# A change to a kernel

A Trainium2 kernel in raw Bass. Each change is traced through the code before it is run; then its result is given, and at the end why.

## The inputs

From the reference program:

~~~python
kernel_name = 'mk_prb_d1_jaxref_r8_bd2c1e'
~~~

The reference program's inputs, by name, type and shape:

~~~text
L0_attn_resid_stream: float32 [8, 256, 128]
L0_attn_attn_mask: int32 [2, 256]
L0_attn_W_q: float32 [16, 128, 64]
L0_attn_W_k: float32 [16, 128, 64]
L0_attn_W_v: float32 [16, 128, 64]
L0_attn_W_o: float32 [16, 64, 128]
L0_attn_b_q: float32 [16, 64]
L0_attn_b_k: float32 [16, 64]
L0_attn_b_v: float32 [16, 64]
L0_attn_b_o: float32 [128]
L0_attn_ln_w: float32 [128]
L0_attn_ln_b: float32 [128]
L0_ffn_W1: float32 [512, 128]
L0_ffn_b1: float32 [512]
L0_ffn_W2: float32 [128, 512]
L0_ffn_b2: float32 [128]
~~~

## The kernel

This version passes the check below. Parts that the changes do not touch are left out, as marked.

~~~python
import numpy as np
import concourse.bass as bass
from concourse import mybir
from contextlib import ExitStack
F32 = mybir.dt.float32
F32R = mybir.dt.float32r
ACT = mybir.ActivationFunctionType
ALU = mybir.AluOpType
AX = mybir.AxisListType
P = 128
B, S, D = 8, 256, 128
H, E = 16, 64
FF = 512
EPS = 1e-5
PAIRS = H // 2
TILES = S // P
NT = B * TILES
# ... lines 18 to 37 stand in the diff
    out = []
    for b in range(-1, B + 1):
        n = 0
        for i in range(PAIRS):
            for kind, index, off in UNITS[i]:
                if 0 <= b + off < B:
                    out.append((b, i, kind, index, b + off, n % 2))
                n += 1
    return out
ALL = all_units()
WHERE = {(u[2], u[3], u[4]): n for n, u in enumerate(ALL)}
# ... lines 49 to 53 left out
def same_bank_before(n):
    return next((m for m in range(n - 1, -1, -1) if ALL[m][5] == ALL[n][5]), None)
COPIES_PER_BATCH = {w: sum(COPIER[k] == w for u in UNITS for k, _, _ in u) for w in ("act", "dve")}
def attention_ffn_kernel(nc, resid, attn_mask, w_q, w_k, w_v, w_o, b_q, b_k, b_v, b_o, ln_w, ln_b,
                         w1, b1, w2, b2, out):
    ctx = ExitStack()
    with ctx:
        def sb(name, shape, dt=F32):
            return ctx.enter_context(nc.sbuf_tensor(name, shape, dt))
        def sem(name):
            return ctx.enter_context(nc.semaphore(name))
        ident = sb("ident", [P, P])
        ones = sb("ones", [P, P])
        tri = sb("tri", [P, 2, P])
        wq_raw = sb("wq_raw", [P, H * E])
        wk_raw = sb("wk_raw", [P, H * E])
        wv_raw = sb("wv_raw", [P, H * E])
        raw = {"q": wq_raw, "k": wk_raw, "v": wv_raw}
        whi = {n: sb(f"w{n}_hi", [P, H * E], F32R) for n in "qkv"}
        wlo = {n: sb(f"w{n}_lo", [P, H * E], F32R) for n in "qkv"}
        wo = sb("wo", [P, PAIRS, D])
        w1_raw = sb("w1_raw", [P, FC, D])
        w2_raw = sb("w2_raw", [D, FF])
        w_abs = sb("w_abs", [P, FF])
        w_below = sb("w_below", [P, FF])
        w1_tern = sb("w1_tern", [P, FC, D])
        w2_tern = sb("w2_tern", [D, FF])
        w1T = sb("w1T", [D, FC, P], F32R)
        w2T = sb("w2T", [P, FC, D])
        abs_sum = sb("abs_sum", [P, 2])
        thr = sb("thr", [P, 2])
        nthr = sb("nthr", [P, 2])
        NVEC = 2 * PAIRS + 2 + FC
        vec_rows = sb("vec_rows", [NVEC, P])
        vecs = sb("vecs", [P, NVEC])
        BQ, BK, LW, LB, B1 = 0, PAIRS, 2 * PAIRS, 2 * PAIRS + 1, 2 * PAIRS + 2
        bv_all = sb("bv_all", [P, H * E])
        bo_all = sb("bo_all", [P, D])
        b2_all = sb("b2_all", [P, D])
# ... lines 93 to 106 stand in the diff
        xnT_lo = sb("xnT_lo", [D, S], F32R)
        x2T = sb("x2T", [D, S])
        x2T_hi = sb("x2T_hi", [D, S], F32R)
        x2T_lo = sb("x2T_lo", [D, S], F32R)
        qT = sb("qT", [P, PAIRS, S])
        kT = sb("kT", [P, PAIRS, S])
        v = sb("v", [P, TILES, H * E])
        hT = sb("hT", [P, FC, S])
        zT = sb("zT", [P, PAIRS, S])
        out_sb = sb("out_sb", [P, TILES, D])
        W = S + P
        prob = sb("prob", [P, NP_BUF, 2, W])
        pT_wide = sb("pT_wide", [P, NPT_BUF, 2, S])
        pT_narrow = sb("pT_narrow", [P, NPT_BUF, 2, P])
        row_max = sb("row_max", [P, NP_BUF, 4])
        neg_max = sb("neg_max", [P, NP_BUF, 4])
        row_sum = sb("row_sum", [P, NP_BUF, 4])
        inv_sum = sb("inv_sum", [P, NP_BUF, 4])
        s_ps = ctx.enter_context(nc.psum_tensor("s_ps", [P, 2, 2, 512], F32))
        ptw_ps = ctx.enter_context(nc.psum_tensor("ptw_ps", [P, 2, S], F32))
        ptn_ps = ctx.enter_context(nc.psum_tensor("ptn_ps", [P, 512], F32))
        m_ps = [ctx.enter_context(nc.psum_tensor(f"m_ps{n}", [P, 512], F32)) for n in range(2)]
        x_in = [sem("x_in0"), sem("x_in1")]
        w_in = {n: sem(f"w{n}_in") for n in "qkv"}
        wo_in = sem("wo_in")
        w12_in = sem("w12_in")
        vec_in = sem("vec_in")
        bias_in = sem("bias_in")
        consts = sem("consts")
        pool_chain = sem("pool_chain")
        dve_chain = sem("dve_chain")
        act_chain = sem("act_chain")
# ... lines 139 to 145 stand in the diff
        abs_total = sem("abs_total")
        tern_ready = sem("tern_ready")
        w1T_ready = sem("w1T_ready")
        w2T_ready = sem("w2T_ready")
        ffn_w_ready = sem("ffn_w_ready")
        res_ready = sem("res_ready")
        norm_ready = sem("norm_ready")
        scores_ready = sem("scores_ready")
        max_ready = sem("max_ready")
        exp_done = sem("exp_done")
        inv_ready = sem("inv_ready")
        prob_ready = sem("prob_ready")
        ptw_ready = sem("ptw_ready")
        ptn_ready = sem("ptn_ready")
        ptw_copied = sem("ptw_copied")
        ptn_copied = sem("ptn_copied")
        units_ready = sem("units_ready")
        act_copied = sem("act_copied")
        dve_copied = sem("dve_copied")
# ... lines 165 to 170 stand in the diff
        out_done = sem("out_done")
        def at(b, rep, value, per_batch):
            return value if isinstance(b, int) else b * per_batch + (value - rep * per_batch)
        def wait(eng, s, b, rep, value, per_batch):
            if value > 0:
                eng.wait_ge(s, at(b, rep, value, per_batch))
        def wait_slot(eng, s, b, rep, slot):
            wait(eng, s, b, rep, PAIRS * rep + slot + 1, PAIRS)
        def wait_unit(eng, b, rep, n):
            wait(eng, units_ready, b, rep, units_done(n), PER_BATCH)
        def wait_copy(eng, b, rep, n):
            who, value = copies_done(n)
            wait(eng, copied[who], b, rep, value, COPIES_PER_BATCH[who])
        def slot_units(rep, i):
            return [(n, u) for n, u in enumerate(ALL) if u[0] == rep and u[1] == i]
        def batches(eng, body):
            for b in range(-1, REGULAR):
                body(b, b)
            with eng.Fori(REGULAR, B - 1) as b:
                body(b, REGULAR)
            body(B - 1, B - 1)
# ... lines 192 to 199 stand in the diff
            x_v = resid.rearrange("b (t p) d -> p (b t) d", p=P)
            sp.dma_start(x_all[:, 0:TILES, :], x_v[:, 0:TILES, :]).then_inc(x_in[0], 16)
# ... lines 202 to 210 stand in the diff
                    return
                wait_copy(sp, b, rep, WHERE["o", 1, rep - 1])
                sp.dma_start(out_v[b - 1], out_sb[:, :, :]).then_inc(out_done, 16)
            batches(sp, body)
            sp.wait_ge(out_done, 16 * B)
        @block.gpsimd
        def _(pool):
# ... lines 218 to 251 stand in the diff
            act.dma_start(vec_rows[BQ:BQ + PAIRS, :], b_q.rearrange("(p two) e -> p (two e)", two=2)).then_inc(vec_in, 16)
            act.dma_start(vec_rows[BK:BK + PAIRS, :], b_k.rearrange("(p two) e -> p (two e)", two=2)).then_inc(vec_in, 16)
# ... lines 254 to 278 stand in the diff
                if kind in "qk":
                    wait_unit(act, b, rep, n)
                    dst, col = (qT, BQ + index) if kind == "q" else (kT, BK + index)
                    nc.scalar.activation(dst[:, index, :], m[:, 0:S], ACT.Identity,
                                         bias=vecs[:, col:col + 1]).then_inc(act_copied, 1)
                elif kind == "f":
                    wait_unit(act, b, rep, n)
                    nc.scalar.activation(hT[:, index, :], m[:, 0:S], ACT.Relu,
                                         bias=vecs[:, B1 + index:B1 + index + 1]).then_inc(act_copied, 1)
                elif kind == "x" and index == "n":
                    wait_unit(act, b, rep, n)
                    nc.scalar.activation(xnT_hi[:, :], m[:, 0:S], ACT.Copy).then_inc(xnhi_ready, 1)
                elif kind == "x":
# ... lines 292 to 328 stand in the diff
                    act.wait_ge(w2T_ready, 1)
# ... lines 330 to 337 stand in the diff
            count = [0]
            def link(ins):
# ... lines 340 to 376 stand in the diff
                                        ALU.subtract).then_inc(w_lo_done, 1)
            def ternary(w, dst, n):
# ... lines 379 to 394 stand in the diff
                    wait(dve, xnhi_ready, b, rep, ub + 1, 1)
                    nc.vector.tensor_tensor(xnT_lo[:, :], m[:, 0:S], xnT_hi[:, :].bitcast(F32), ALU.subtract)\
                        .then_inc(dve_copied, 1)
                elif kind == "x":
                    wait(dve, x2_ready, b, rep, ub + 1, 1)
                    nc.vector.tensor_copy(x2T_hi[:, :], x2T[:, :]).then_inc(x2hi_ready, 1)
                    wait(dve, x2hi_ready, b, rep, ub + 1, 1)
                    nc.vector.tensor_tensor(x2T_lo[:, :], x2T[:, :], x2T_hi[:, :].bitcast(F32), ALU.subtract)\
                        .then_inc(dve_copied, 1)
                elif kind == "z":
                    wait_unit(dve, b, rep, n)
                    nc.vector.tensor_copy(zT[:, index, :], m[:, 0:S]).then_inc(dve_copied, 1)
                elif kind == "o":
                    wait_unit(dve, b, rep, n)
                    if index == 0:
                        wait(dve, out_done, b, rep, 16 * (rep - 1), 16)
                    row = (b - 1) * TILES + index
# ... lines 412 to 456 stand in the diff
            pe.wait_ge(consts, 3)
            pe.wait_ge(vec_in, 16 * 5)
            nc.tensor.transpose(ptn_ps[:, 0:NVEC], vec_rows[:, :], ident[0:NVEC, 0:NVEC]).then_inc(vecs_T, 1)
            def split_product(dst, lhs_hi, lhs_lo, rhs_hi, rhs_lo):
                nc.tensor.matmul(dst, lhs_lo, rhs_hi, start=True, stop=False)
                nc.tensor.matmul(dst, lhs_hi, rhs_lo, start=False, stop=False)
                return nc.tensor.matmul(dst, lhs_hi, rhs_hi, start=False, stop=True)
            def unit(n, u, b, rep):
                _, i, kind, index, ub, bank = u
                m = m_ps[bank]
                before = same_bank_before(n)
                if before is not None:
                    wait_copy(pe, b, rep, before)
# ... lines 470 to 483 stand in the diff
                    nc.tensor.matmul(m[:, 0:S], w1T[:, index, :], xnT_lo[:, :], start=True, stop=False)
                    last = nc.tensor.matmul(m[:, 0:S], w1T[:, index, :], xnT_hi[:, :], start=False, stop=True)
                elif kind == "x":
                    if index == "n":
                        wait(pe, norm_ready, b, rep, ub + 1, 1)
                    src = xn_cur if index == "n" else xh_cur
                    for t in range(TILES):
                        last = nc.tensor.transpose(m[:, t * P:t * P + P], src[:, t, :], ident[:, :])
                elif kind == "o":
                    if rep == 1 and index == 0:
                        pe.wait_ge(wo_in, 16)
                    if index == 0:
                        wait_copy(pe, b, rep, WHERE["f", FC - 1, ub])
                        wait_copy(pe, b, rep, WHERE["z", PAIRS - 1, ub])
                    toks = slice(index * P, index * P + P)
                    for c in range(FC):
                        nc.tensor.matmul(m[:, 0:D], hT[:, c, toks], w2T[:, c, :], start=(c == 0), stop=False)
                    for p in range(PAIRS):
                        last = nc.tensor.matmul(m[:, 0:D], zT[:, p, toks], wo[:, p, :], start=False, stop=(p == PAIRS - 1))
# ... lines 503 to 510 stand in the diff
                        nc.tensor.matmul(m[h * E:h * E + E, 0:S], v[:, 0, cols], pT_wide[:, j, h, :],
                                         start=True, stop=False)
                    for h in range(2):
                        cols = slice((2 * index + h) * E, (2 * index + h) * E + E)
                        last = nc.tensor.matmul(m[h * E:h * E + E, P:S], v[:, 1, cols], pT_narrow[:, j, h, :],
                                                start=False, stop=True)
                last.then_inc(units_ready, 1)
            def scores(b, rep, i):
                wait_copy(pe, b, rep, WHERE["k", i, rep])
                wait_slot(pe, exp_done, b, rep, i - 2)
                for part in range(2):
                    for h in range(2):
                        rows = slice(h * E, h * E + E)
                        bank = s_ps[:, i % 2, h, :]
                        if part == 0:
                            nc.tensor.matmul(bank[:, 0:S], qT[rows, i, P:S], kT[rows, i, :], start=True, stop=True)
                        else:
# ... lines 528 to 559 stand in the diff
                    last.then_inc(w1T_ready, 1)
                    for c in range(FC):
# ... lines 562 to 567 stand in the diff
        "L0_ffn_W1", "L0_ffn_b1", "L0_ffn_W2", "L0_ffn_b2"]
def kernel(**inputs):
    import concourse.bacc as bacc
    from concourse.bass_utils import run_bass_kernel_spmd
    nc = bacc.Bacc("TRN2", target_bir_lowering=False, num_devices=1)
# ... lines 573 to 577 left out
    args.append(nc.dram_tensor("out", (B, S, D), F32, kind="ExternalOutput").ap())
# ... lines 579 to 581 left out
~~~

## The check

Each version is built for the chip and then run in the instruction-level simulator with its race detector on. The run must end, and the outputs must be finite and agree with the reference within bounds. A version can fail by a data race, a semaphore race, a deadlock, NaN or inf, wrong values, a read of memory that it has not written, or a refusal by the build. The simulator fills memory that was never written with NaN and refuses most reads of bytes that still belong to an earlier tile.

## Change 1, to the kernel above

~~~diff
--- before.py
+++ after.py
@@ -18,20 +18,28 @@
 FC = FF // P
 SCALE = E ** -0.5
 MASKED = -3.0e38
-LAG = 2
+LAG_T = 2
+LAG_Z = 3
 NP_BUF = 4
 NPT_BUF = 2
+LN_SLOTS = (0, 2, 4)
+LN_STEPS = 5
 REGULAR = 2
-UNITS = [
-    [("q", 2, 0), ("k", 2, 0), ("v", (0, 1), 0), ("z", 6, -1)],
-    [("q", 3, 0), ("k", 3, 0), ("z", 7, -1)],
-    [("q", 4, 0), ("k", 4, 0), ("o", 0, -1), ("o", 1, -1), ("z", 0, 0)],
-    [("q", 5, 0), ("k", 5, 0), ("v", (1, 0), 0), ("f", 0, 0), ("z", 1, 0)],
-    [("q", 6, 0), ("k", 6, 0), ("v", (1, 1), 0), ("f", 1, 0), ("z", 2, 0)],
-    [("q", 7, 0), ("k", 7, 0), ("f", 2, 0), ("f", 3, 0), ("x", "n", 1), ("x", "h", 1), ("z", 3, 0)],
-    [("q", 0, 1), ("k", 0, 1), ("z", 4, 0)],
-    [("q", 1, 1), ("k", 1, 1), ("v", (0, 0), 1), ("z", 5, 0)],
-]
+def slot_plan(i):
+    pair = (i + 1) % PAIRS
+    late = (i - LAG_Z) % PAIRS
+    ahead = int(i + 1 >= PAIRS)
+    first = {3: [("o", 1, -1)]}.get(i, [])
+    extra = {0: [("v", (0, 0), 0)],
+             1: [("v", (0, 1), 0)],
+             2: [("o", 0, -1)],
+             4: [("v", (1, 0), 0), ("f", 0, 0)],
+             5: [("v", (1, 1), 0), ("f", 1, 0), ("f", 2, 0)],
+             6: [("f", 3, 0), ("x", "n", 1), ("x", "h", 1)]}.get(i, [])
+    return ["scores", ("q", pair, ahead), "turn_wide", ("k", pair, ahead), "turn_narrow",
+            *first, ("z", late, 0 if i >= LAG_Z else -1), *extra]
+PLAN = [slot_plan(i) for i in range(PAIRS)]
+UNITS = [[u for u in steps if not isinstance(u, str)] for steps in PLAN]
 COPIER = {"q": "act", "k": "act", "v": "dve", "f": "act", "x": "dve", "o": "dve", "z": "dve"}
 PER_BATCH = sum(len(u) for u in UNITS)
 def all_units():
@@ -93,14 +101,11 @@
         bias_out = sb("bias_out", [P, D])
         x_all = sb("x_all", [P, NT, D])
         x_res = sb("x_res", [P, NT, D])
-        xn_all = sb("xn_all", [P, NT, D])
-        stats = sb("stats", [P, NT, 6])
-        mv1 = sb("mv1", [P, NT, 2])
-        mv2 = sb("mv2", [P, NT, 2])
-        veps = sb("veps", [P, NT])
-        std = sb("std", [P, NT])
-        r1 = sb("r1", [P, NT])
-        r2 = sb("r2", [P, NT])
+        stats = sb("stats", [P, TILES, 6])
+        mv = [sb(f"mv{n}", [P, TILES, 2]) for n in range(2)]
+        veps = [sb(f"veps{n}", [P, TILES]) for n in range(2)]
+        rstd = [sb(f"rstd{n}", [P, TILES]) for n in range(2)]
+        power = sb("power", [P, TILES])
         xn_cur = sb("xn_cur", [P, TILES, D])
         xh_cur = sb("xh_cur", [P, TILES, D])
         xnT_hi = sb("xnT_hi", [D, S], F32R)
@@ -139,7 +144,8 @@
         w_hi_done = sem("w_hi_done")
         w_lo_done = sem("w_lo_done")
         var_ready = sem("var_ready")
-        std_ready = sem("std_ready")
+        rstd_ready = sem("rstd_ready")
+        ln_step = sem("ln_step")
         vecs_T = sem("vecs_T")
         vecs_ready = sem("vecs_ready")
         abs_ready = sem("abs_ready")
@@ -165,6 +171,7 @@
         copied = {"act": act_copied, "dve": dve_copied}
         xnhi_ready = sem("xnhi_ready")
         x2_ready = sem("x2_ready")
+        wv_lo_done = sem("wv_lo_done")
         x2hi_ready = sem("x2hi_ready")
         masked = sem("masked")
         maxed = sem("maxed")
@@ -192,8 +199,8 @@
             body(B, B)
         def has_scores(rep):
             return 0 <= rep < B
-        def has_tail(rep, i):
-            return 0 <= PAIRS * rep + i - LAG < PAIRS * B
+        def has_pair(rep, i):
+            return 0 <= PAIRS * rep + i < PAIRS * B
         block = ctx.enter_context(nc.Block())
         @block.sync
         def _(sp):
@@ -202,9 +209,15 @@
             for n, w in (("q", w_q), ("k", w_k)):
                 sp.dma_start(raw[n][:, :].rearrange("d (h e) -> d h e", h=H),
                              w.rearrange("h d e -> d h e")).then_inc(w_in[n], 16)
+            sp.dma_start(w1_raw[:, :, :], w1.rearrange("(c p) d -> p c d", p=P)).then_inc(w12_in, 16)
+            sp.dma_start(w2_raw[:, :], w2).then_inc(w12_in, 16)
+            sp.dma_start(wv_raw[:, :].rearrange("d (h e) -> d h e", h=H),
+                         w_v.rearrange("h d e -> d h e")).then_inc(w_in["v"], 16)
             sp.dma_start(x_all[:, TILES:NT, :], x_v[:, TILES:NT, :]).then_inc(x_in[1], 16)
+            sp.dma_start(bv_all[:, :], b_v.rearrange("(a h) e -> a (h e)", a=1).broadcast_to([P, H * E])).then_inc(bias_in, 16)
             sp.dma_start(bo_all[:, :], b_o.rearrange("(a d) -> a d", a=1).broadcast_to([P, D])).then_inc(bias_in, 16)
             sp.dma_start(b2_all[:, :], b2.rearrange("(a d) -> a d", a=1).broadcast_to([P, D])).then_inc(bias_in, 16)
+            sp.dma_start(wo[:, :, :], w_o.rearrange("(p two) e d -> (two e) p d", two=2)).then_inc(wo_in, 16)
             out_v = out.rearrange("b (t p) d -> b p t d", p=P)
             def body(b, rep):
                 if not 1 <= rep:
@@ -218,34 +231,46 @@
             nc.gpsimd.memset(ident[:, :], 0.0).then_inc(pool_chain, 1)
             nc.gpsimd.memset(tri[:, :, :], 0.0).then_inc(pool_chain, 1)
             nc.gpsimd.memset(ones[:, :], 1.0).then_inc(consts, 1)
+            nc.gpsimd.memset(power[:, :], -0.5)
             pool.wait_ge(pool_chain, 2)
             nc.gpsimd.affine_select(out=ident[:, :], in_=ident[:, :], compare_op=ALU.not_equal, fill=1.0,
                                     base=0, pattern=[[-1, P]], channel_multiplier=1).then_inc(consts, 1)
             nc.gpsimd.affine_select(out=tri[:, :, :], in_=tri[:, :, :], compare_op=ALU.is_ge, fill=MASKED,
                                     base=0, pattern=[[0, 2], [-1, P]], channel_multiplier=1).then_inc(consts, 1)
-            pool.wait_ge(bias_in, 32)
-            nc.gpsimd.tensor_tensor(bias_out[:, :], bo_all[:, :], b2_all[:, :], ALU.add).then_inc(pool_chain, 1)
-            pool.wait_ge(pool_chain, 3)
-            for s in x_in:
-                pool.wait_ge(s, 16)
-            for t in range(0, NT, TILES):
-                last = nc.gpsimd.tensor_tensor(x_res[:, t:t + TILES, :], x_all[:, t:t + TILES, :],
-                                               bias_out[:, :].unsqueeze(1).broadcast_to([P, TILES, D]), ALU.add)
-            last.then_inc(res_ready, 1)
+            def inverse_root(n, b, rep, lb):
+                wait(pool, var_ready, b, rep, 2 * lb + n + 1, 2)
+                nc.gpsimd.tensor_tensor(rstd[n][:, :], veps[n][:, :], power[:, :], ALU.pow).then_inc(rstd_ready, 1)
             def body(b, rep):
+                if rep == -1:
+                    inverse_root(0, b, rep, 0)
+                    inverse_root(1, b, rep, 0)
+                    pool.wait_ge(w_hi_done, 3)
+                    nc.gpsimd.tensor_tensor(wlo["v"][:, :], raw["v"][:, :], whi["v"][:, :].bitcast(F32),
+                                            ALU.subtract).then_inc(wv_lo_done, 1)
                 for i in range(PAIRS):
-                    if not 0 <= PAIRS * rep + i - 1 < PAIRS * B:
-                        continue
-                    wait_slot(pool, inv_ready, b, rep, i - 1)
-                    j = (i - 1) % NP_BUF
-                    nc.gpsimd.tensor_tensor(prob[:, j, 0, S:W], prob[:, j, 0, S:W],
-                                            inv_sum[:, j, 2:3].broadcast_to([P, P]), ALU.mult)
-                    nc.gpsimd.tensor_scalar(prob[:, j, 1, S:W], prob[:, j, 1, S:W], inv_sum[:, j, 3:4], 0.0,
-                                            ALU.mult, ALU.add)
-                    for h in range(2):
-                        last = nc.gpsimd.tensor_scalar(prob[:, j, h, 0:S], prob[:, j, h, 0:S],
-                                                       inv_sum[:, j, h:h + 1], 0.0, ALU.mult, ALU.add)
-                    last.then_inc(prob_ready, 1)
+                    if has_pair(rep, i - 1):
+                        wait_slot(pool, inv_ready, b, rep, i - 1)
+                        j = (i - 1) % NP_BUF
+                        nc.gpsimd.tensor_tensor(prob[:, j, 0, S:W], prob[:, j, 0, S:W],
+                                                inv_sum[:, j, 2:3].broadcast_to([P, P]), ALU.mult)
+                        nc.gpsimd.tensor_scalar(prob[:, j, 1, S:W], prob[:, j, 1, S:W], inv_sum[:, j, 3:4], 0.0,
+                                                ALU.mult, ALU.add)
+                        for h in range(2):
+                            last = nc.gpsimd.tensor_scalar(prob[:, j, h, 0:S], prob[:, j, h, 0:S],
+                                                           inv_sum[:, j, h:h + 1], 0.0, ALU.mult, ALU.add)
+                        last.then_inc(prob_ready, 1)
+                    if 0 <= rep < B - 1 and i in (LN_SLOTS[0], LN_SLOTS[1]):
+                        inverse_root(LN_SLOTS.index(i), b, rep, rep + 1)
+                    if rep == 0 and i == 1:
+                        pool.wait_ge(bias_in, 48)
+                        nc.gpsimd.tensor_tensor(bias_out[:, :], bo_all[:, :], b2_all[:, :], ALU.add)\
+                            .then_inc(pool_chain, 1)
+                        pool.wait_ge(pool_chain, 3)
+                        for t in range(0, NT, TILES):
+                            last = nc.gpsimd.tensor_tensor(x_res[:, t:t + TILES, :], x_all[:, t:t + TILES, :],
+                                                           bias_out[:, :].unsqueeze(1).broadcast_to([P, TILES, D]),
+                                                           ALU.add)
+                        last.then_inc(res_ready, 1)
             batches(pool, body)
         @block.scalar
         def _(act):
@@ -254,25 +279,13 @@
             act.dma_start(vec_rows[LW:LW + 1, :], ln_w.rearrange("(a d) -> a d", a=1)).then_inc(vec_in, 16)
             act.dma_start(vec_rows[LB:LB + 1, :], ln_b.rearrange("(a d) -> a d", a=1)).then_inc(vec_in, 16)
             act.dma_start(vec_rows[B1:B1 + FC, :], b1.rearrange("(c p) -> c p", p=P)).then_inc(vec_in, 16)
-            act.dma_start(wv_raw[:, :].rearrange("d (h e) -> d h e", h=H),
-                          w_v.rearrange("h d e -> d h e")).then_inc(w_in["v"], 16)
-            act.dma_start(bv_all[:, :], b_v.rearrange("(a h) e -> a (h e)", a=1).broadcast_to([P, H * E])).then_inc(w_in["v"], 16)
-            act.dma_start(w1_raw[:, :, :], w1.rearrange("(c p) d -> p c d", p=P)).then_inc(w12_in, 16)
-            act.dma_start(w2_raw[:, :], w2).then_inc(w12_in, 16)
-            act.dma_start(wo[:, :, :], w_o.rearrange("(p two) e d -> (two e) p d", two=2)).then_inc(wo_in, 16)
-            def square_root(n, lo, hi):
-                act.wait_ge(var_ready, n)
-                nc.scalar.activation(std[:, lo:hi], veps[:, lo:hi], ACT.Sqrt).then_inc(std_ready, 1)
             def high_part(name):
-                act.wait_ge(w_in[name], 32 if name == "v" else 16)
+                act.wait_ge(w_in[name], 16)
                 nc.scalar.activation(whi[name][:, :], raw[name][:, :], ACT.Copy).then_inc(w_hi_done, 1)
-            square_root(1, 0, TILES)
             high_part("q")
-            square_root(2, 0, TILES)
             act.wait_ge(vecs_T, 1)
             nc.scalar.activation(vecs[:, :], ptn_ps[:, 0:NVEC], ACT.Copy).then_inc(vecs_ready, 1)
             act.wait_ge(vecs_ready, 1)
-            high_part("k")
             def copy_unit(n, u, b, rep):
                 _, _, kind, index, _, bank = u
                 m = m_ps[bank]
@@ -292,37 +305,33 @@
                     wait_unit(act, b, rep, n)
                     nc.scalar.activation(x2T[:, :], m[:, 0:S], ACT.Identity, bias=vecs[:, LB:LB + 1],
                                          scale=vecs[:, LW:LW + 1]).then_inc(x2_ready, 1)
-            def body(b, rep):
-                for i in range(PAIRS):
-                    if has_tail(rep, i):
-                        j = (i - LAG) % NPT_BUF
-                        prev = PAIRS * rep + i - LAG - NPT_BUF
-                        if prev >= 0:
-                            wait_unit(act, b, rep, WHERE["z", prev % PAIRS, prev // PAIRS])
-                        wait_slot(act, ptw_ready, b, rep, i - LAG)
-                        nc.scalar.activation(pT_wide[:, j, :, :], ptw_ps[:, :, :], ACT.Copy).then_inc(ptw_copied, 1)
-                    if rep == -1 and i == 6:
-                        high_part("v")
-                        act.wait_ge(w12_in, 32)
-                        nc.scalar.activation(w_abs[:, :], w1_raw[:, :, :].rearrange("p c d -> p (c d)"), ACT.Abs,
-                                             accum_out=abs_sum[:, 0:1]).then_inc(act_chain, 1)
-                        act.wait_ge(act_chain, 1)
-                        nc.scalar.activation(w_abs[:, :], w2_raw[:, :], ACT.Abs, accum_out=abs_sum[:, 1:2])\
-                            .then_inc(abs_ready, 1)
-                    for n, u in slot_units(rep, i):
-                        copy_unit(n, u, b, rep)
-                    if has_scores(rep):
-                        wait_slot(act, max_ready, b, rep, i)
-                        j = i % NP_BUF
-                        for h in range(2):
-                            nc.scalar.activation(prob[:, j, h, 0:S], s_ps[:, i % 2, h, 0:S], ACT.Exp,
-                                                 bias=neg_max[:, j, h:h + 1], scale=SCALE,
-                                                 accum_out=row_sum[:, j, h:h + 1])
-                            last = nc.scalar.activation(prob[:, j, h, S:W], s_ps[:, i % 2, h, S:W], ACT.Exp,
-                                                        bias=neg_max[:, j, 2 + h:3 + h], scale=SCALE,
-                                                        accum_out=row_sum[:, j, 2 + h:3 + h])
-                        last.then_inc(exp_done, 1)
-                if rep == -1:
+            def exponentials(b, rep, i, h):
+                j = i % NP_BUF
+                if h == 0:
+                    wait_slot(act, max_ready, b, rep, i)
+                nc.scalar.activation(prob[:, j, h, 0:S], s_ps[:, i % 2, h, 0:S], ACT.Exp, bias=neg_max[:, j, h:h + 1],
+                                     scale=SCALE, accum_out=row_sum[:, j, h:h + 1])
+                last = nc.scalar.activation(prob[:, j, h, S:W], s_ps[:, i % 2, h, S:W], ACT.Exp,
+                                            bias=neg_max[:, j, 2 + h:3 + h], scale=SCALE,
+                                            accum_out=row_sum[:, j, 2 + h:3 + h])
+                if h == 1:
+                    last.then_inc(exp_done, 1)
+            def copy_wide(b, rep, i):
+                prev = i - LAG_T - NPT_BUF
+                if has_pair(rep, prev):
+                    wait_unit(act, b, rep, WHERE["z", prev % PAIRS, rep + prev // PAIRS])
+                wait_slot(act, ptw_ready, b, rep, i - LAG_T)
+                nc.scalar.activation(pT_wide[:, (i - LAG_T) % NPT_BUF, :, :], ptw_ps[:, :, :], ACT.Copy)\
+                    .then_inc(ptw_copied, 1)
+            def prepare_ffn(step):
+                if step == 0:
+                    act.wait_ge(w12_in, 32)
+                    nc.scalar.activation(w_abs[:, :], w1_raw[:, :, :].rearrange("p c d -> p (c d)"), ACT.Abs,
+                                         accum_out=abs_sum[:, 0:1]).then_inc(act_chain, 1)
+                    act.wait_ge(act_chain, 1)
+                    nc.scalar.activation(w_abs[:, :], w2_raw[:, :], ACT.Abs, accum_out=abs_sum[:, 1:2])\
+                        .then_inc(abs_ready, 1)
+                else:
                     act.wait_ge(w1T_ready, 1)
                     nc.scalar.activation(w1T[:, :, :].rearrange("d c p -> d (c p)"), ptn_ps[:, :], ACT.Copy)\
                         .then_inc(ffn_w_ready, 1)
@@ -330,8 +339,25 @@
                     nc.scalar.activation(w2T[:, :, :].rearrange("p c d -> p (c d)"),
                                          ptw_ps[:, :, :].rearrange("p a b -> p (a b)"), ACT.Copy)\
                         .then_inc(ffn_w_ready, 1)
-                    square_root(3, TILES, NT)
-                    square_root(4, TILES, NT)
+            def body(b, rep):
+                for i in range(PAIRS):
+                    units = slot_units(rep, i)
+                    if rep == -1 and i == PAIRS - 1:
+                        high_part("k")
+                    if has_pair(rep, i - 1):
+                        exponentials(b, rep, i - 1, 0)
+                    for n, u in units[:1]:
+                        copy_unit(n, u, b, rep)
+                    if has_pair(rep, i - 1):
+                        exponentials(b, rep, i - 1, 1)
+                    if has_pair(rep, i - LAG_T):
+                        copy_wide(b, rep, i)
+                    for n, u in units[1:]:
+                        copy_unit(n, u, b, rep)
+                    if rep == 0 and i < 2:
+                        prepare_ffn(i)
+                if rep == -1:
+                    high_part("v")
             batches(act, body)
         @block.vector
         def _(dve):
@@ -340,37 +366,40 @@
                 count[0] += 1
                 ins.then_inc(dve_chain, 1)
                 dve.wait_ge(dve_chain, count[0])
-            def variances(src, mv, lo, hi):
-                for t in range(lo, hi):
-                    last = nc.vector.bn_stats(stats[:, t, :], src[:, t, :])
-                link(last)
-                for t in range(lo, hi):
-                    last = nc.vector.bn_aggr(mv[:, t, :], stats[:, t, :])
-                link(last)
-                nc.vector.tensor_scalar(veps[:, lo:hi], mv[:, lo:hi, 1], EPS, None, ALU.add).then_inc(var_ready, 1)
-            def layernorms(group, lo, hi):
-                dve.wait_ge(x_in[group], 16)
-                variances(x_all, mv1, lo, hi)
-                dve.wait_ge(std_ready, 2 * group + 1)
-                link(nc.vector.reciprocal(r1[:, lo:hi], std[:, lo:hi]))
-                for t in range(lo, hi):
-                    last = nc.vector.tensor_scalar(xn_all[:, t, :], x_all[:, t, :], mv1[:, t, 0:1], r1[:, t:t + 1],
+            def tiles_of(b, t):
+                n = b * TILES + t
+                return slice(n, n + 1) if isinstance(b, int) else bass.ds(n, 1)
+            def ln_wait(b, rep, lb, step):
+                wait(dve, ln_step, b, rep, LN_STEPS * lb + step, LN_STEPS)
+            def ln_statistics(n, b, rep, lb):
+                for t in range(TILES):
+                    src = x_all[:, tiles_of(b + (lb - rep), t), :] if n == 0 else xn_cur[:, t:t + 1, :]
+                    last = nc.vector.bn_stats(stats[:, t, :], src.rearrange("p a d -> p (a d)"))
+                last.then_inc(ln_step, 1)
+                ln_wait(b, rep, lb, 1 + 3 * n)
+                for t in range(TILES):
+                    last = nc.vector.bn_aggr(mv[n][:, t, :], stats[:, t, :])
+                last.then_inc(ln_step, 1)
+                ln_wait(b, rep, lb, 2 + 3 * n)
+                nc.vector.tensor_scalar(veps[n][:, :], mv[n][:, :, 1], EPS, None, ALU.add).then_inc(var_ready, 1)
+            def ln_apply(n, b, rep, lb):
+                wait(dve, rstd_ready, b, rep, 2 * lb + n + 1, 2)
+                dst = (xn_cur, xh_cur)[n]
+                for t in range(TILES):
+                    src = x_all[:, tiles_of(b + (lb - rep), t), :] if n == 0 else xn_cur[:, t:t + 1, :]
+                    last = nc.vector.tensor_scalar(dst[:, t:t + 1, :], src, mv[n][:, t, 0:1], rstd[n][:, t:t + 1],
                                                    ALU.subtract, ALU.mult)
-                link(last)
-                variances(xn_all, mv2, lo, hi)
-                dve.wait_ge(std_ready, 2 * group + 2)
-                link(nc.vector.reciprocal(r2[:, lo:hi], std[:, lo:hi]))
-            def normalise(b):
-                for t in range(TILES):
-                    n = b * TILES + t
-                    if isinstance(b, int):
-                        tile, one = slice(n, n + 1), slice(n, n + 1)
-                    else:
-                        tile, one = bass.ds(n, 1), bass.ds(n, 1)
-                    nc.vector.tensor_copy(xn_cur[:, t:t + 1, :], xn_all[:, tile, :])
-                    last = nc.vector.tensor_scalar(xh_cur[:, t:t + 1, :], xn_all[:, tile, :], mv2[:, one, 0],
-                                                   r2[:, one], ALU.subtract, ALU.mult)
-                last.then_inc(norm_ready, 1)
+                last.then_inc(ln_step if n == 0 else norm_ready, 1)
+                if n == 0:
+                    ln_wait(b, rep, lb, 3)
+            def ln_stage(stage, b, rep, lb):
+                if stage == 0:
+                    ln_statistics(0, b, rep, lb)
+                elif stage == 1:
+                    ln_apply(0, b, rep, lb)
+                    ln_statistics(1, b, rep, lb)
+                else:
+                    ln_apply(1, b, rep, lb)
             def low_part(name, n):
                 dve.wait_ge(w_hi_done, n)
                 nc.vector.tensor_tensor(wlo[name][:, :], raw[name][:, :], whi[name][:, :].bitcast(F32),
@@ -379,16 +408,15 @@
                 link(nc.vector.tensor_scalar(w_below[:, :], w, nthr[:, n:n + 1], None, ALU.is_lt))
                 return nc.vector.scalar_tensor_tensor(out=dst, in0=w, scalar=thr[:, n:n + 1], in1=w_below[:, :],
                                                       op0=ALU.is_gt, op1=ALU.subtract)
-            layernorms(0, 0, TILES)
-            normalise(0)
+            dve.wait_ge(x_in[0], 16)
+            for stage in range(3):
+                ln_stage(stage, -1, -1, 0)
             def copy_unit(n, u, b, rep):
                 _, _, kind, index, ub, bank = u
                 m = m_ps[bank]
                 if kind == "v":
                     half, t = index
                     wait_unit(dve, b, rep, n)
-                    if rep == -1:
-                        dve.wait_ge(w_in["v"], 32)
                     cols = slice(half * 512, half * 512 + 512)
                     nc.vector.tensor_tensor(v[:, t, cols], m[:, :], bv_all[:, cols], ALU.add).then_inc(dve_copied, 1)
                 elif kind == "x" and index == "n":
@@ -412,45 +440,56 @@
                     tile = slice(row, row + 1) if isinstance(b, int) else bass.ds(row, 1)
                     nc.vector.tensor_tensor(out_sb[:, index:index + 1, :], m[:, 0:D].unsqueeze(1), x_res[:, tile, :],
                                             ALU.add).then_inc(dve_copied, 1)
+            def inverse_sums(b, rep, i):
+                wait_slot(dve, exp_done, b, rep, i)
+                j = i % NP_BUF
+                nc.vector.reciprocal(inv_sum[:, j, :], row_sum[:, j, :]).then_inc(inv_ready, 1)
+            def row_maxima(b, rep, i):
+                wait_slot(dve, scores_ready, b, rep, i)
+                sc = s_ps[:, i % 2, :, :]
+                j = i % NP_BUF
+                diag = sc[:, :, P:W]
+                mask = tri[:, :, :].rearrange("p a k -> p (a k)").unsqueeze(1).broadcast_to([P, 2, 2 * P])
+                nc.vector.tensor_tensor(diag, diag, mask, ALU.add).then_inc(masked, 1)
+                wait_slot(dve, masked, b, rep, i)
+                nc.vector.reduce_max(row_max[:, j, 0:2], sc[:, :, 0:S], AX.X)
+                nc.vector.reduce_max(row_max[:, j, 2:4], sc[:, :, S:W], AX.X).then_inc(maxed, 1)
+                wait_slot(dve, maxed, b, rep, i)
+                nc.vector.tensor_scalar(neg_max[:, j, :], row_max[:, j, :], -SCALE, None, ALU.mult)\
+                    .then_inc(max_ready, 1)
+            def copy_narrow(b, rep, i):
+                wait_slot(dve, ptn_ready, b, rep, i - LAG_T)
+                nc.vector.tensor_copy(pT_narrow[:, (i - LAG_T) % NPT_BUF, :, :],
+                                      ptn_ps[:, 0:S].rearrange("p (h q) -> p h q", h=2)).then_inc(ptn_copied, 1)
+            def ternary_weights():
+                dve.wait_ge(abs_total, 1)
+                link(nc.vector.tensor_scalar(thr[:, :], ptn_ps[:, 64:66], 0.5 / (FF * D), 0.5 * EPS, ALU.mult, ALU.add))
+                link(nc.vector.tensor_scalar(nthr[:, :], thr[:, :], -1.0, None, ALU.mult))
+                link(ternary(w1_raw[:, :, :].rearrange("p c d -> p (c d)"),
+                             w1_tern[:, :, :].rearrange("p c d -> p (c d)"), 0))
+                ternary(w2_raw[:, :], w2_tern[:, :], 1).then_inc(tern_ready, 1)
             def body(b, rep):
                 for i in range(PAIRS):
-                    if 0 <= PAIRS * rep + i - 1 < PAIRS * B:
-                        wait_slot(dve, exp_done, b, rep, i - 1)
-                        j = (i - 1) % NP_BUF
-                        nc.vector.reciprocal(inv_sum[:, j, :], row_sum[:, j, :]).then_inc(inv_ready, 1)
+                    if rep == -1 and i == PAIRS - 1:
+                        low_part("q", 1)
+                        low_part("k", 2)
+                    if has_pair(rep, i - 1):
+                        inverse_sums(b, rep, i - 1)
                     if has_scores(rep):
-                        wait_slot(dve, scores_ready, b, rep, i)
-                        sc = s_ps[:, i % 2, :, :]
-                        j = i % NP_BUF
-                        diag = sc[:, :, P:W]
-                        mask = tri[:, :, :].rearrange("p a k -> p (a k)").unsqueeze(1).broadcast_to([P, 2, 2 * P])
-                        nc.vector.tensor_tensor(diag, diag, mask, ALU.add).then_inc(masked, 1)
-                        wait_slot(dve, masked, b, rep, i)
-                        nc.vector.reduce_max(row_max[:, j, 0:2], sc[:, :, 0:S], AX.X)
-                        nc.vector.reduce_max(row_max[:, j, 2:4], sc[:, :, S:W], AX.X).then_inc(maxed, 1)
-                        wait_slot(dve, maxed, b, rep, i)
-                        nc.vector.tensor_scalar(neg_max[:, j, :], row_max[:, j, :], -SCALE, None, ALU.mult)\
-                            .then_inc(max_ready, 1)
-                    if has_tail(rep, i):
-                        wait_slot(dve, ptn_ready, b, rep, i - LAG)
-                        nc.vector.tensor_copy(pT_narrow[:, (i - LAG) % NPT_BUF, :, :],
-                                              ptn_ps[:, 0:S].rearrange("p (h q) -> p h q", h=2)).then_inc(ptn_copied, 1)
-                    if rep == -1 and i == 6:
-                        for n, name in enumerate("qkv"):
-                            low_part(name, n + 1)
+                        row_maxima(b, rep, i)
+                    if has_pair(rep, i - LAG_T):
+                        copy_narrow(b, rep, i)
+                    if rep == 0 and i == 0:
+                        dve.wait_ge(x_in[1], 16)
+                        dve.wait_ge(bias_in, 48)
+                    if rep == 1 and i == 0:
+                        dve.wait_ge(res_ready, 1)
                     for n, u in slot_units(rep, i):
                         copy_unit(n, u, b, rep)
-                    if i == 3 and 0 <= rep < B - 1:
-                        normalise(b + 1)
-                if rep == -1:
-                    dve.wait_ge(abs_total, 1)
-                    link(nc.vector.tensor_scalar(thr[:, :], ptn_ps[:, 64:66], 0.5 / (FF * D), 0.5 * EPS, ALU.mult, ALU.add))
-                    link(nc.vector.tensor_scalar(nthr[:, :], thr[:, :], -1.0, None, ALU.mult))
-                    link(ternary(w1_raw[:, :, :].rearrange("p c d -> p (c d)"),
-                                 w1_tern[:, :, :].rearrange("p c d -> p (c d)"), 0))
-                    ternary(w2_raw[:, :], w2_tern[:, :], 1).then_inc(tern_ready, 1)
-                    layernorms(1, TILES, NT)
-                    dve.wait_ge(res_ready, 1)
+                    if 0 <= rep < B - 1 and i in LN_SLOTS:
+                        ln_stage(LN_SLOTS.index(i), b, rep, rep + 1)
+                    if rep == 0 and i == 1:
+                        ternary_weights()
             batches(dve, body)
         @block.tensor
         def _(pe):
@@ -470,14 +509,14 @@
                 if kind in "qk":
                     if rep == -1:
                         pe.wait_ge(w_lo_done, 1 if kind == "q" else 2)
-                    if index in (0, 1):
+                    if index == 0:
                         wait_copy(pe, b, rep, WHERE["x", "h", ub])
                     cols = slice(index * P, index * P + P)
                     last = split_product(m[:, 0:S], whi[kind][:, cols], wlo[kind][:, cols], x2T_hi[:, :], x2T_lo[:, :])
                 elif kind == "v":
                     half, t = index
-                    if rep == -1:
-                        pe.wait_ge(w_lo_done, 3)
+                    if rep == 0:
+                        pe.wait_ge(wv_lo_done, 1)
                     cols, toks = slice(half * 512, half * 512 + 512), slice(t * P, t * P + P)
                     last = split_product(m[:, :], x2T_hi[:, toks], x2T_lo[:, toks], whi["v"][:, cols], wlo["v"][:, cols])
                 elif kind == "f":
@@ -503,8 +542,8 @@
                 else:
                     if index in (0, PAIRS // 2):
                         wait_copy(pe, b, rep, WHERE["v", (index // (PAIRS // 2), 1), ub])
-                    wait_slot(pe, ptw_copied, b, rep, i - LAG)
-                    wait_slot(pe, ptn_copied, b, rep, i - LAG)
+                    wait_slot(pe, ptw_copied, b, rep, i - LAG_Z)
+                    wait_slot(pe, ptn_copied, b, rep, i - LAG_Z)
                     j = index % NPT_BUF
                     for h in range(2):
                         cols = slice((2 * index + h) * E, (2 * index + h) * E + E)
@@ -528,32 +567,29 @@
                             last = nc.tensor.matmul(bank[:, S:W], qT[rows, i, 0:P], kT[rows, i, 0:P],
                                                     start=True, stop=True)
                 last.then_inc(scores_ready, 1)
-            def transposes(b, rep, i):
-                if rep == 0 and i == LAG:
+            def turn_wide(b, rep, i):
+                if rep == 0 and i == LAG_T:
                     pe.wait_ge(ffn_w_ready, 2)
-                wait_slot(pe, prob_ready, b, rep, i - LAG)
-                wait_slot(pe, ptw_copied, b, rep, i - LAG - 1)
-                wait_slot(pe, ptn_copied, b, rep, i - LAG - 1)
-                j = (i - LAG) % NP_BUF
+                wait_slot(pe, prob_ready, b, rep, i - LAG_T)
+                wait_slot(pe, ptw_copied, b, rep, i - LAG_T - 1)
+                j = (i - LAG_T) % NP_BUF
                 for h in range(2):
                     nc.tensor.transpose(ptw_ps[:, h, 0:P], prob[:, j, h, S:W], ident[:, :])
                     last = nc.tensor.transpose(ptw_ps[:, h, P:S], prob[:, j, h, 0:P], ident[:, :])
                 last.then_inc(ptw_ready, 1)
+            def turn_narrow(b, rep, i):
+                wait_slot(pe, ptn_copied, b, rep, i - LAG_T - 1)
+                j = (i - LAG_T) % NP_BUF
                 for h in range(2):
                     last = nc.tensor.transpose(ptn_ps[:, h * P:h * P + P], prob[:, j, h, P:S], ident[:, :])
                 last.then_inc(ptn_ready, 1)
-            def body(b, rep):
-                for i in range(PAIRS):
-                    if has_scores(rep):
-                        scores(b, rep, i)
-                    if has_tail(rep, i):
-                        transposes(b, rep, i)
-                    for n, u in slot_units(rep, i):
-                        unit(n, u, b, rep)
-                if rep == -1:
+            def prepare_ffn(step):
+                if step == 0:
                     pe.wait_ge(abs_ready, 1)
                     pe.wait_ge(vecs_ready, 1)
-                    nc.tensor.matmul(ptn_ps[:, 64:66], ones[:, :], abs_sum[:, :], start=True, stop=True).then_inc(abs_total, 1)
+                    nc.tensor.matmul(ptn_ps[:, 64:66], ones[:, :], abs_sum[:, :], start=True, stop=True)\
+                        .then_inc(abs_total, 1)
+                else:
                     pe.wait_ge(tern_ready, 1)
                     for c in range(FC):
                         last = nc.tensor.transpose(ptn_ps[:, c * P:c * P + P], w1_tern[:, c, :], ident[:, :])
@@ -562,6 +598,23 @@
                         last = nc.tensor.transpose(ptw_ps[:, c // 2, (c % 2) * P:(c % 2) * P + P],
                                                    w2_tern[:, c * P:c * P + P], ident[:, :])
                     last.then_inc(w2T_ready, 1)
+            def body(b, rep):
+                for i in range(PAIRS):
+                    units = iter(slot_units(rep, i))
+                    for step in PLAN[i]:
+                        if step == "scores":
+                            if has_scores(rep):
+                                scores(b, rep, i)
+                        elif step == "turn_wide":
+                            if has_pair(rep, i - LAG_T):
+                                turn_wide(b, rep, i)
+                        elif step == "turn_narrow":
+                            if has_pair(rep, i - LAG_T):
+                                turn_narrow(b, rep, i)
+                        elif 0 <= rep + step[2] < B:
+                            unit(*next(units), b, rep)
+                    if rep == 0 and i < 2:
+                        prepare_ffn(i)
             batches(pe, body)
 _INS = ["L0_attn_resid_stream", "L0_attn_attn_mask", "L0_attn_W_q", "L0_attn_W_k", "L0_attn_W_v", "L0_attn_W_o",
         "L0_attn_b_q", "L0_attn_b_k", "L0_attn_b_v", "L0_attn_b_o", "L0_attn_ln_w", "L0_attn_ln_b",
~~~

### Trace

1. Hunks in order.
   - Constants: `LAG` becomes `LAG_T = 2` and `LAG_Z = 3`; `UNITS` now comes from `slot_plan`. This sets the order of uses of `m_ps`.
   - Tiles: `xn_all`, `std`, `r1`, `r2` go; `mv`, `veps`, `rstd` (two each) and `power` come.
   - Semaphores: `rstd_ready`, `ln_step`, `wv_lo_done` replace `std_ready`.
   - sp: more loads, with `bias_in` now 48 and `w_in["v"]` 16.
   - Pool: memset of `power`, `inverse_root`, low part of v, late `x_res`.
   - ACT: exponentials one slot later and split by head; `prepare_ffn` in rep 0.
   - DVE: per-batch layernorm in slots 0, 2, 4; ternary work in rep 0 slot 1.
   - PE: transposes split around k; z waits use `LAG_Z`; ffn preparation in rep 0.

2. Unit plan. Slot 0 is q1, k1, z5(-1), v(0,0); slot 2 is q3, k3, z7(-1), o0(-1); slot 3 is q4, k4, o1(-1), z0; slot 6 is q7, k7, z3, f3, xn(+1), xh(+1); slot 7 is q0(+1), k0(+1), z4. Pairs give 24 and extras 12, so 36 per batch. This is even, so `n % 2` alternates across batches. PE's test `0 <= rep + step[2] < B` matches the filter in `all_units`, so `next(units)` stays in step.

3. Are tiles overwritten too early? `x2T` is rewritten by xh in slot 6, after q7, k7 and v(1,1) in slot 5. `xnT` is rewritten by xn after f3 in the same slot. `zT[0]` is rewritten by z0 in slot 3, after o1, which stands first. `hT` f0 comes in slot 4, after o1. v half 0 is rewritten in slots 0 and 1, after z3 in slot 6; v half 1 in slots 4 and 5, after z7 in slot 2. Each copier waits on `units_ready` of the later unit, directly or through ACT, and the Trainium skill states that matmuls complete in program order. These close.

4. Attention buffers. At slot i, `copy_wide` writes `pT_wide[(i-2)%2]`, last read by z of pair i-4, which PE issues in slot i-1; `wait_unit(... WHERE["z", prev % PAIRS, rep + prev // PAIRS])` covers it. At slot 0, prev is -4, giving z4 of rep-1, as issued in slot 7. `pT_narrow` is covered because DVE copied that z in slot i-1. z waits for pair i-3 by `i - LAG_Z`, and its `j` has the same parity. For `prob`, exp of pair i needs `max_ready` of i, which DVE gives after its slot i-2 wait on `ptn_ready` for pair i-4. Closed.

5. Deadlock? At slot i PE's scores wait for exp i-2, made by ACT in slot i-1. ACT's second-head exp in slot i stands behind the q copy, whose PE unit needs only slot i-1 copies. DVE's `copy_narrow` waits on `turn_narrow`, which follows q and k, both copied by ACT. Pool in slot 0 waits `var_ready` from the end of DVE slot 0. That needs PE slot 0, whose transposes use pair -2, already scaled. Slot 2 is alike: PE needs pair 0, scaled by Pool in slot 1. No cycle.

6. Start. In rep -1 only slots 6 and 7 hold units. ACT makes q high early and k at slot 7; DVE makes q and k low at slot 7 before its units; PE waits `w_lo_done` 1 and 2. ACT makes v high at the end of rep -1, so Pool's `w_hi_done` reaches 3, then `wv_lo_done` frees PE's v. In rep 0 slot 0 ACT gives `abs_ready` and PE writes `ptn_ps[:, 64:66]`. In slot 1 DVE reads it, and after `tern_ready` PE transposes. `turn_wide` at i = 2 waits `ffn_w_ready` 2. Closed.

7. Pool lost `for s in x_in: pool.wait_ge(s, 16)`. Is `x_all` landed when `x_res` is formed? In rep 0 slot 1 Pool first waits `inv_ready` 1. DVE gives that in its slot 1, after `dve.wait_ge(x_in[0], 16)` and `dve.wait_ge(x_in[1], 16)` in slot 0. The order passes through DVE. `pool_chain` counts two memsets and `bias_out`, so 3 is right. `bias_in` 48 is three loads, all of them awaited. Closed.

8. Layernorm counts. Per batch `ln_step` rises 5: stats 1, aggr 2, apply 3, stats 4, aggr 5; the waits are 1, 2, 3, 4, 5. `var_ready` and `rstd_ready` rise 2 per batch; values are 2*lb+1 and 2*lb+2. Inside the loop, `at` with rep 2 and lb 3 gives 2b+3 and 2b+4, right. `veps` and `mv` reuse is ordered by `rstd_ready`. `xn_cur` is rewritten in slot 2, after PE's read in slot 6 of the batch before, and DVE copied that unit. Closed.

9. PSUM. `s_ps` takes four banks; `ptw_ps`, `ptn_ps` and both `m_ps` take one each, eight in all. Exp of i-1 and scores of i use opposite parities. For xn, DVE waits `xnhi_ready` before reading the bank ACT read. No collision.

10. `power`: who orders the write before the first read? The write is `nc.gpsimd.memset(power[:, :], -0.5)`, with no increment. The read is in `inverse_root`: `nc.gpsimd.tensor_tensor(rstd[n][:, :], veps[n][:, :], power[:, :], ALU.pow)`. The next line, `pool.wait_ge(pool_chain, 2)`, is met by the ident and tri memsets, both issued before this one. The two affine selects increment `consts`, which Pool never awaits.

11. Does the wait inside `inverse_root` carry the order? It is `var_ready >= 1`. DVE reaches that after `x_in[0]` and its own `ln_step` waits; none descends from Pool. So nothing Pool waits on before the first pow follows completion of the memset. The second pow is covered, since `var_ready` 2 follows `rstd_ready` 1, made by a later Pool instruction.

12. Does the queue itself suffice? The Trainium skill's GPSIMD page says consecutive Pool instructions are not a barrier, and names the hazard for partitions that a different core wrote. Here each core reads its own 16 partitions, and two affine selects lie between, so stale data on the chip is improbable. A detector that follows semaphores still sees a write and a read with no edge. The kernel chains the same shape everywhere else: memset to affine select by `pool_chain` 2, and `bias_out` to its reader by `pool_chain` 3. `power` alone has no such link.

13. Remaining legality: the pow has three SBUF operands of [128, 2], so Pool touches no PSUM. Whether `ALU.pow` is taken there, the Trainium skill does not say. SBUF shrinks by `xn_all`, so space is no matter.

14. Weighing: values, counts and progress all trace cleanly. The one unordered access is the first read of `power`, met at the very first layernorm on every schedule. Whether it counts depends on the detector asking for a semaphore within the Pool queue. The forecast is a data race on `power`, with a pass as the close alternative.

Verdict before the run: it fails with a data race (chance of passing: 42 in 100).

### Result

The version failed with a data race.

~~~text
RaceCondition: Single-core race (core 0)
READ(power) without proper synchronization with prior op WRITE(power) which is Pool instruction #8, but this READ is only synchronized with Pool instructions through #6.
Prior Instruction I-94 :  PL Memset out=[dt.float32@power_set:[[2, 128], [1, 2]]] mode=Const constant=3204448256 
Current Instruction I-103 :  PL TensorTensor wait:S[var_ready]>=1 out=[dt.float32@rstd0_set:[[2, 128], [1, 2]]] in=[dt.float32@veps0_set:[[2, 128], [1, 2]], dt.float32@power_set:[[2, 128], [1, 2]]] op=AluOpType.pow  update:S[rstd_ready]++1
~~~

## Trying a fix

Steps 10 and 11 found it: the write is I-94, Pool instruction #8, the memset of `power`; the read is I-103, the first pow into `rstd0`, synchronized only through #6. A counted completion on `pool_chain` must precede the pow, with the later count raised.

~~~diff
--- before.py
+++ after.py
@@ -232,6 +232,6 @@
             nc.gpsimd.memset(tri[:, :, :], 0.0).then_inc(pool_chain, 1)
             nc.gpsimd.memset(ones[:, :], 1.0).then_inc(consts, 1)
-            nc.gpsimd.memset(power[:, :], -0.5)
-            pool.wait_ge(pool_chain, 2)
+            nc.gpsimd.memset(power[:, :], -0.5).then_inc(pool_chain, 1)
+            pool.wait_ge(pool_chain, 3)
             nc.gpsimd.affine_select(out=ident[:, :], in_=ident[:, :], compare_op=ALU.not_equal, fill=1.0,
                                     base=0, pattern=[[-1, P]], channel_multiplier=1).then_inc(consts, 1)
@@ -266,5 +266,5 @@
                         nc.gpsimd.tensor_tensor(bias_out[:, :], bo_all[:, :], b2_all[:, :], ALU.add)\
                             .then_inc(pool_chain, 1)
-                        pool.wait_ge(pool_chain, 3)
+                        pool.wait_ge(pool_chain, 4)
                         for t in range(0, NT, TILES):
                             last = nc.gpsimd.tensor_tensor(x_res[:, t:t + TILES, :], x_all[:, t:t + TILES, :],
~~~

Three memsets now raise `pool_chain` to 3, and Pool waits for 3 before the affine selects, so every later pow follows the write of `power`. `bias_out` makes 4, and its reader waits for 4. The memsets need nothing from another engine, so the wait adds no cycle. The remaining risk is a second fault, in the values of the pow or in the moved layernorm and attention work, that the first stop hid. Chance of passing: 77 in 100.

The patched version passed the check.

The run confirms the cure: the access that stopped the failing version now stands behind a counted completion, and no second fault appeared; the patched version was not run on a chip. Nothing of the change is undone. The raised wait also holds both affine selects behind the fill of `power`, which they do not read. The order does not have to come from `pool_chain`: a semaphore of its own for the fill, awaited before the first pow, would give the same order without holding the affine selects; that form was not run.

## Why change 1 failed

The deciding rule is the race detector's, as its message shows: a Pool read of what an earlier Pool instruction wrote needs a wait or an explicit drain between them, and queue order does not replace it. Before the change `power` did not exist: ACT took the square root, and `std_ready` ordered it before DVE's reciprocal. The Trainium skill's GPSIMD page names stale reads where a different core wrote the partitions; here each core reads what it wrote, so harm on a chip is unlikely.

The trace in hindsight. The forecast was right, and steps 10 and 11 decided it.

The result settles the doubt left in steps 12 and 14: this detector does want a wait or an explicit drain between a write and a read of the same bytes in the Pool queue. Step 13 left `ALU.pow` on Pool open; the patched version keeps that line and passes, values included. The 3 that step 7 counted for `bias_out` was right for the failing version and is 4 in the patched version.

To carry over. When a Pool instruction reads what an earlier Pool instruction wrote, check that before the read stands an explicit Pool drain, or a wait that counts an increment of the write or of a later Pool compute instruction, directly or through other engines. Where the mend adds an increment to a semaphore already in use, recount every later wait on it.
